# A change to a kernel

A Trainium2 kernel in Tile. Each change is traced through the code before it is run; then its result is given, and at the end why.

## The inputs

From the reference program:

~~~python
kernel_name = 'mk_gnn_resnorm_d1_gnn_r8_b42399'
_drawn_inputs = setup_inputs
def setup_inputs(seed: int=0):
    np.random.seed(seed)
    _w = jnp.asarray
    def _rec_inputs():
        import jax
        import jax.numpy as jnp
        _gk = jax.random.key(seed)
        x = -0.000202 + 1 * jax.random.normal(jax.random.fold_in(_gk, 1), (12500, 128), jnp.float32)
        _s = jax.random.randint(jax.random.fold_in(_gk, 2), (200000,), 0, 12500, jnp.int32)
        _d = jax.random.randint(jax.random.fold_in(_gk, 3), (200000,), 0, 12500, jnp.int32)
        _loop = jnp.arange(12500, dtype=jnp.int32)
        src = jnp.concatenate([_s, _d, _loop])
        dst = jnp.concatenate([_d, _s, _loop])
        _o = jnp.argsort(dst, stable=True)
        src = src[_o]
        dst = dst[_o]
        return (x, src, dst)
    x, src, dst = _rec_inputs()
    def _L0_gnn_setup():
        import jax, jax.numpy as jnp
        import numpy as np
        N_NODES = 6250
        N_EDGES = 100000
        IN_FEAT = 128
        OUT_FEAT = 128
        key = jax.random.key(seed)
        ks = jax.random.split(key, 9)
        s = 1.0 / np.sqrt(IN_FEAT)
        return {'x': jax.random.normal(ks[0], (N_NODES, IN_FEAT), dtype=jnp.float32), 'src': jax.random.randint(ks[1], (N_EDGES,), 0, N_NODES), 'dst': jax.random.randint(ks[2], (N_EDGES,), 0, N_NODES), 'W1': jax.random.uniform(ks[3], (IN_FEAT, OUT_FEAT), jnp.float32, -s, s), 'b1': jax.random.uniform(ks[4], (OUT_FEAT,), jnp.float32, -s, s), 'W2': jax.random.uniform(ks[5], (OUT_FEAT, 1), jnp.float32, -s, s), 'b2': jax.random.uniform(ks[6], (1,), jnp.float32, -s, s), 'W4': jax.random.uniform(ks[7], (IN_FEAT, OUT_FEAT), jnp.float32, -s, s), 'b4': jax.random.uniform(ks[8], (OUT_FEAT,), jnp.float32, -s, s)}
    _L0_gnn_all = _L0_gnn_setup()
    _L0_gnn_in = {k: v for k, v in _L0_gnn_all.items() if k in ('W1', 'b1', 'W2', 'b2', 'W4', 'b4')}
    del _L0_gnn_all
    return {'x': x, 'src': src, 'dst': dst, 'L0_gnn_W1': _L0_gnn_in['W1'], 'L0_gnn_b1': _L0_gnn_in['b1'], 'L0_gnn_W2': _L0_gnn_in['W2'], 'L0_gnn_b2': _L0_gnn_in['b2'], 'L0_gnn_W4': _L0_gnn_in['W4'], 'L0_gnn_b4': _L0_gnn_in['b4']}
def setup_inputs(seed=0):
    import zlib
    import numpy as np
    out = dict(_drawn_inputs(seed))
    spreads = {}
    factors = {'L0_gnn_b1': 26.638}
    for name, (base, spread) in spreads.items():
        noise = np.random.default_rng([zlib.crc32(name.encode()), seed]).standard_normal(out[name].shape)
        drawn = base * np.exp(spread * noise) if base else spread * noise
        out[name] = jnp.asarray(drawn.astype(out[name].dtype))
    for name, factor in factors.items():
        out[name] = (out[name] * factor).astype(out[name].dtype)
    return out
~~~

## The kernel

This version passes the check below. Parts that the changes do not touch are left out, as marked.

~~~python
from contextlib import ExitStack, contextmanager
import concourse.bass as bass
import concourse.tile as tile
from concourse import mybir
from concourse.bass import IndirectOffsetOnAxis, ds
from concourse.masks import make_identity
from concourse._compat import with_exitstack
# ... lines 8 to 13 stand in the diff
SP = mybir.EngineType.SP
P = 128
D = 128
K = 8
BE = K * P
SUB = 2
WB = 96
SW = 41
AW = 130
G = 4
TC = 8
TG = 7
NZ = 10
AHEAD = 4
# ... lines 28 to 33 stand in the diff
    ctx: ExitStack,
    tc: tile.TileContext,
    x: bass.AP,
    src: bass.AP,
    dst: bass.AP,
    W1: bass.AP,
    b1: bass.AP,
    W2: bass.AP,
    b2: bass.AP,
    W4: bass.AP,
    b4: bass.AP,
    out: bass.AP,
):
# ... lines 47 to 58 stand in the diff
        t = max(1, (N - n0) // P)
        p_ = min(P, (N - n0) // t)
        chunks.append((n0, p_, t))
        n0 += p_ * t
# ... lines 63 to 100 stand in the diff
    for name, v in (("b1_r", b1), ("w2_r", W2), ("b4_r", b4)):
        rows[name] = const.tile([P, D], F32, name=name)
        nc.sync.dma_start(
            rows[name], bass.AP(tensor=v.tensor, offset=v.offset, ap=[[0, P], [1, D]]))
    b4_r, b1_r, w2_r = rows["b4_r"], rows["b1_r"], rows["w2_r"]
    b2_c = const.tile([P, 1], F32, name="b2_c")
    nc.sync.dma_start(b2_c, bass.AP(tensor=b2.tensor, offset=b2.offset, ap=[[0, P], [1, 1]]))
    nc.sync.dma_start(wts[:, 1, :], W4)
    ident_b = const.tile([P, P], BF16, name="ident_b")
    iota_row = const.tile([P, P], F32, name="iota_row")
    nc.gpsimd.iota(iota_row, pattern=[[1, P]], base=0, channel_multiplier=0,
                   allow_small_or_imprecise_dtypes=True)
    iota_p = const.tile([P, 1], F32, name="iota_p")
    nc.gpsimd.iota(iota_p, pattern=[[0, 1]], base=0, channel_multiplier=1,
                   allow_small_or_imprecise_dtypes=True)
    lag = const.tile([P, P], F32, name="lag")
    nc.gpsimd.iota(lag, pattern=[[-1, P]], base=0, channel_multiplier=1,
                   allow_small_or_imprecise_dtypes=True)
    wneg = const.tile([P, D], F32, name="wneg")
    eps_c = const.tile([P, 1], F32, name="eps_c")
    nc.vector.memset(eps_c, EPS)
    ones_r = const.tile([1, P], F32, name="ones_r")
# ... lines 123 to 136 stand in the diff
            return c
        ge = [at_least(f"ge{i}", i * SW) for i in range(4)]
        eb = [at_least(f"eb{i}", 3 * SW + i) for i in range(1, 4)]
        m12 = const.tile([P, 1], F32, name="m12")
        nc.vector.tensor_sub(m12, ge[3], ge[1])
        m2 = const.tile([P, 1], F32, name="m2")
        nc.vector.tensor_sub(m2, ge[3], ge[2])
        one_c = const.tile([P, 1], F32, name="one_c")
        nc.vector.tensor_sub(one_c, ge[3], eb[2])
        place_c = const.tile([P, 1], F32, name="place_c")
        nc.vector.tensor_add(place_c, ge[1], ge[2])
        nc.vector.tensor_scalar(place_c, place_c, -float(SW), None, op0=OP.mult)
        nc.vector.tensor_add(place_c, place_c, iota_p)
        nc.vector.scalar_tensor_tensor(place_c, ge[3], -4.0 * N, place_c, op0=OP.mult, op1=OP.add)
        yb_buf = [const.tile([P, D], F32, name=f"yb{i}") for i in range(2)]
        bh = const.tile([P, D], BF16, name="bh")
        b1_s = const.tile([P, D], F32, name="b1_s")
        e_c = const.tile([P, 1], F32, name="e_c")
        nc.vector.memset(b1_s, 0.0)
        for i in range(3):
            nc.vector.tensor_copy(bh, b1_r)
            nc.vector.tensor_scalar(e_c, iota_p, float(WB + i), None, op0=OP.is_equal)
            nc.vector.scalar_tensor_tensor(b1_s, bh, e_c, b1_s, op0=OP.mult, op1=OP.add)
# ... lines 160 to 162 left out
        behind = const.tile([P, P], F32, name="behind")
        nc.vector.memset(behind, -4.0)
        for i in range(3):
            nc.vector.tensor_copy(behind[:WB, i * SW:(i + 1) * SW], lag[:WB, :SW])
        at = behind[WB:, 3 * SW:3 * SW + 3]
        nc.vector.tensor_scalar(at, lag[WB:, 3 * SW:3 * SW + 3], float(WB - 3 * SW), 4.25,
                                op0=OP.is_equal, op1=OP.mult)
        nc.vector.tensor_scalar(at, at, -4.0, None, op0=OP.add)
        return place_c, one_c, m12, m2, yb_buf, behind
    wx_buf = [const.tile([P, K, AW], F32, name=f"wx{i}") for i in range(3)]
    for t in wx_buf:
        nc.vector.memset(t[:, :, D + 1:], 1.0)
# ... lines 175 to 191 stand in the diff
    base_c = const.tile([P, NK, SUB], F32, name="base_c")
    base_cs = base_c.rearrange("p b h -> p (b h)")
# ... lines 194 to 200 stand in the diff
        nc.vector.tensor_scalar(base_b[:, b0:b1_], base_r[:, c0:c1:SUB], float(N - WB), None,
                                op0=OP.min)
        nc.vector.tensor_copy(base_f[:, c0:c1], base_r[:, c0:c1])
        pb = ps.tile([P, G, P], F32, name="pw").rearrange("p g d -> p (g d)")[:, :c1 - c0]
        nc.tensor.matmul(pb, ones_r, base_f[:, c0:c1], start=True, stop=True)
        first = first_c[:, c0:c1]
        nc.vector.tensor_copy(first, pb)
        for h in range(SUB):
            nc.vector.tensor_scalar(base_c[:, b0:b1_, h], first[:, ::SUB], float(N - WB), None,
                                    op0=OP.min)
        nc.vector.tensor_scalar(first, first, float(N - SW), None, op0=OP.min)
        nc.vector.tensor_sub(far[:, c0:c1], first, base_cs[:, c0:c1])
        nc.vector.memset(far[WB:, c0:c1], 0.25)
        lo = max(b0, 1)
        nc.vector.tensor_sub(step_c[:, lo:b1_], base_c[:, lo:b1_, 0], base_c[:, lo - 1:b1_ - 1, 0])
    def check_bases():
        nc.vector.tensor_copy(bad[:, 0:1], base_c[:, 0:1, 0])
        nc.vector.tensor_scalar(bad[:, 1:2], base_c[:, NK - 1:, 0], -1.0, float(N - WB),
                                op0=OP.mult, op1=OP.add)
        nc.vector.tensor_reduce(bad[:, 2:3], step_c, AX.X, OP.max)
        nc.vector.tensor_scalar(bad[:, 2:3], bad[:, 2:3], -float(WB), None, op0=OP.add)
        nc.vector.tensor_reduce(bad[:, 3:4], step_c, AX.X, OP.min)
        nc.vector.tensor_scalar(bad[:, 3:4], bad[:, 3:4], -1.0, None, op0=OP.mult)
    checked = [4]
    def check(t, width):
        c = checked[0]
        checked[0] += 2
        n = t.shape[0]
        nc.vector.tensor_reduce(bad[:n, c:c + 1], t, AX.XY, OP.max)
        nc.vector.tensor_reduce(bad[:n, c + 1:c + 2], t, AX.XY, OP.min)
        nc.vector.tensor_scalar(bad[:n, c:c + 1], bad[:n, c:c + 1], -float(width - 1), None,
# ... lines 232 to 289 stand in the diff
        name="ps_h", bufs=2, space=bass.MemoryType.PSUM
    ) as ps_h, tc.tile_pool(
        name="ps_l", bufs=1, space=bass.MemoryType.PSUM
    ) as ps_l:
        parts, blocks = {}, {}
# ... lines 295 to 298 left out
        def table_load(c):
# ... lines 300 to 302 left out
            xt = xt[:, h % 2 * BE:(h % 2 + 1) * BE].rearrange("p (t d) -> p t d", d=D)
# ... lines 304 to 306 left out
        def table_chunk(c, xt):
            n0, np_, m = chunks[c]
            zt = zbuf[NX + c % 3]
            py = ps_h.tile([P, K, D], F32, name="ph")
            for g0 in range(0, m, G):
                g = min(G, m - g0)
                px = ps_l.tile([P, G, P], F32, name="pd" if g0 else "pw")
                for j in range(g):
                    nc.tensor.transpose(px[:, j, :np_], xt[:np_, g0 + j, :], ident[:np_, :np_])
                xT = tp.tile([P, G, P], F32, name="txT")
                nc.scalar.activation(xT[:, :g, :np_], px[:, :g, :np_], AF.Copy)
                for j in range(g):
                    pe = nc.tensor.matmul(py[:np_, g0 + j, :], xT[:, j, :np_], wts[:, 0, :],
                                          start=True, stop=True)
            dve = nc.vector.tensor_copy(zt[:np_, :m, :D], py[:np_, :m, :])
            act = nc.scalar.activation(zt[:np_, :m, D:], xt[:np_, :m, :], AF.Copy)
# ... lines 323 to 326 left out
        def after(instructions):
            with ExitStack() as stack:
                for i in instructions:
                    stack.enter_context(tc.issue_after(i.ins))
                yield
        def load_block(b):
            base = nc.values_load(base_b[0:1, b:b + 1], engines=[SP], min_val=0, max_val=N - WB,
                                  skip_runtime_bounds_check_because="base_b is at most N - WB")
            xw = wp.tile([P, D], F32, name="xw", bufs=5)
            nc.sync.dma_start(xw[:WB], x[ds(base, WB), :])
            blocks[b] = {"base": base, "xw": xw}
        def window(b):
            d = blocks[b]
            pw = ps_l.tile([P, G, P], F32, name="pw")[:, 0, :]
            nc.tensor.transpose(pw[:, :WB], d["xw"][:WB], ident[:WB, :WB])
            xwT = wp.tile([P, P], F32, name="xwT", bufs=4)
            nc.scalar.activation(xwT[:, :WB], pw[:, :WB], AF.Copy)
            pw = ps_l.tile([P, G, P], F32, name="pw")[:, 0, :]
            nc.tensor.matmul(pw[:WB], xwT[:, :WB], wts[:, 0, :], start=True, stop=True)
            yb = yb_buf[b % 2]
            nc.scalar.activation(yb[:WB], pw[:WB], AF.Copy)
            ns = min(SUB, NS - b * SUB)
            py = ps_l.tile([P, G, P], F32, name="pw")[:, :ns, :]
            for h in range(ns):
                pick = wp.tile([P, P], F32, name="pick")
                nc.vector.tensor_scalar(pick[:YB], behind[:YB],
                                        far[:YB, b * SUB + h:b * SUB + h + 1], None,
                                        op0=OP.is_equal)
                nc.tensor.matmul(py[:, h, :], pick[:YB], yb[:YB], start=True, stop=True)
            yh = wp.tile([P, SUB, D], BF16, name="yh")
            nc.scalar.activation(yh[:, :ns, :], py, AF.Copy)
            nc.vector.scalar_tensor_tensor(py, yh[:, :ns, :], m12, py, op0=OP.mult, op1=OP.add)
            ym = wp.tile([P, SUB, D], BF16, name="ym")
            nc.scalar.activation(ym[:, :ns, :], py, AF.Copy)
            y3 = wp.tile([P, SUB, D], BF16, name="y3")
            nc.vector.scalar_tensor_tensor(y3[:, :ns, :], ym[:, :ns, :], m2, py,
                                           op0=OP.mult, op1=OP.add)
# ... lines 364 to 372 stand in the diff
            parts[s] = {"oh": oh}
        def spread_y(s):
            d = parts[s]
            b, h = divmod(s, SUB)
            d["ph"] = ps_h.tile([P, K, D], F32, name="ph")
            for k in range(tiles(s) if s >= NH else 0):
                nc.tensor.matmul(d["ph"][:, k, :], d["oh"][:, k, :], blocks[b]["y3"][:, h, :],
# ... lines 380 to 389 stand in the diff
            b, h = divmod(s, SUB)
            for k0 in range(0, K, G):
                px = ps_l.tile([P, G, P], F32, name="pw")
                for j in range(G):
                    nc.tensor.transpose(px[:, j, :], rows_of(s)[:, k0 + j, :], ident)
                xT = tp.tile([P, G, P], F32, name="txT")
                nc.scalar.activation(xT, px, AF.Copy)
                for j in range(G):
                    ph = d["ph"][:, k0 + j, :]
                    nc.tensor.matmul(ph, d["oh"][:, k0 + j, :], blocks[b]["y3"][:, h, :],
                                     start=True, stop=False)
                    nc.tensor.matmul(ph, xT[:, j, :], wneg, start=False, stop=True)
        def weights(s):
            n = tiles(s)
            d = parts[s]
            zs = rows_of(s)
            xs = zs if s < NH else zs[:, :, D:]
            wx = wx_buf[s % 3]
            h = wp.tile([P, K, D], F32, name="h")
# ... lines 409 to 422 stand in the diff
            for k in range(n):
                scaled = nc.scalar.activation(wx[:, k, :D], xs[:, k, :], AF.Copy,
                                              scale=wx[:, k, D:D + 1])
            return summed, scaled
        def add_up(s):
            n = tiles(s)
            d = parts.pop(s)
            b, h = divmod(s, SUB)
            bd = blocks[b]
            if h == 0:
                bd["pa"] = ps_l.tile([P, AW], F32, name="pa")
                if carry[0] is not None:
                    sh = wp.tile([P, P], F32, name="sh")
                    nc.vector.tensor_scalar(sh[:WB, :WB], lag[:WB, :WB], step_c[:WB, b:b + 1],
                                            None, op0=OP.is_equal)
                    nc.tensor.matmul(bd["pa"][:WB], sh[:WB, :WB], carry[0][:WB],
                                     start=True, stop=False)
            end = h == SUB - 1 or s == NS - 1
            if end:
                bd["pu"] = ps_l.tile([P, G, P], F32, name="pw")[:, 0, :]
                nc.tensor.matmul(bd["pu"][:WB], ones_r[:, :WB], b4_r[0:1, :],
                                 start=True, stop=False)
                nc.tensor.matmul(bd["pu"][:WB], bd["xwT"][:, :WB], wts[:, 1, :],
                                 start=False, stop=True)
            for k in range(n):
                nc.tensor.matmul(bd["pa"][:WB], d["ow"][:, k, :], wx_buf[s % 3][:, k, :],
                                 start=h == 0 and k == 0 and carry[0] is None,
                                 stop=end and k == n - 1)
            if end:
                total(b)
        def total(b):
            d = blocks.pop(b)
# ... lines 455 to 472 stand in the diff
            nc.vector.bn_aggr(mv[:WB, i, :], st[:WB])
            of.append(d["base"])
            left = NK - 1 - b
            if len(of) == LB or (left < 12 and len(of) == 2 and left != 2) or left in (0, 1, 3):
                m = len(of)
                sd = wp.tile([P, LB], F32, name="sd")
                rooted[0] = nc.scalar.activation(
                    sd[:WB, :m], mv[:WB, :m, 1], AF.Sqrt, bias=eps_c[:WB])
                nc.vector.reciprocal(sd[:WB, :m], sd[:WB, :m])
                ready.extend((base, v[:WB, j, :], mv[:WB, j, 0:1], sd[:WB, j:j + 1])
                             for j, base in enumerate(of))
                batch.clear()
            for _ in range(min(1 if left >= 12 else 3, len(ready))):
                base, vb, mean, rstd = ready.pop(0)
                o = wp.tile([P, D], F32, name="o", bufs=4)
                nc.vector.tensor_scalar(o[:WB], vb, mean, rstd, op0=OP.subtract, op1=OP.mult)
                nc.sync.dma_start(out[ds(base, WB), :], o[:WB])
            assert left or not ready
        def fetch(b):
            if b < NK:
                load_block(b)
        xts, done = [], []
        def chunk():
# ... lines 496 to 511 stand in the diff
        while len(done) < len(chunks):
            chunk()
# ... lines 514 to 524 stand in the diff
            one_hot(0)
            spread_y(0)
# ... lines 527 to 537 stand in the diff
                fetch(s // SUB + 2)
                if s + SUB < NS:
                    window(s // SUB + 1)
            if s + 1 < NS:
                spread_y(s + 1)
            if s < NS - 1:
                one_hot_w(s)
            if s == NS - 2:
                one_hot_w(s + 1)
            if s < NS:
                weighted = weights(s)
            if s + 2 < NS:
                one_hot(s + 2)
            if s > 1:
                with after(weighted if s == NS else [rooted[0]] if s > NS else []):
                    add_up(s - 2)
    bad_i = const.tile([P, 1], I32, name="bad_i")
    with tc.tile_pool(name="post_ps", bufs=1, space=bass.MemoryType.PSUM) as pps:
        one = const.tile([P, 1], F32, name="one")
        nc.vector.tensor_reduce(one, bad, AX.X, OP.max)
        pb = pps.tile([P, P], F32, name="pb2")
        nc.tensor.transpose(pb, one.to_broadcast([P, P]), ident)
        nc.vector.tensor_reduce(one, pb, AX.X, OP.max)
# ... lines 561 to 572 stand in the diff
    groups = [(t, min(TG, NF - t), P) for t in range(0, NF, TG)]
    if N % P:
        groups.append((NF, 1, N % P))
    with tc.tile_pool(name="g_dram", bufs=1, space=bass.MemoryType.DRAM) as dram:
        z = dram.tile([NR, 2 * D], F32, name="z")
        acc = dram.tile([NR, AW], F32, name="acc")
        with tc.tile_pool(name="g_pre", bufs=1) as ep:
            ZW = 3 * AW
            zero = ep.tile([P, ZW], F32, name="zero")
            nc.vector.memset(zero, 0.0)
            acc_flat = acc.rearrange("(p r) c -> p (r c)", p=P)
            for c in range(0, NR // P * AW, ZW):
                c1 = min(c + ZW, NR // P * AW)
                nc.scalar.dma_start(acc_flat[:, c:c1], zero[:, :c1 - c])
            for r in range(N, NR, P):
                n = min(P, NR - r)
                nc.scalar.dma_start(z[r:r + n, :], zero[:n, :2 * D])
        with tc.tile_pool(name="g_tab", bufs=2) as tp, tc.tile_pool(
            name="g_tab_ps", bufs=2, space=bass.MemoryType.PSUM
        ) as tps:
            for t0, nt, n in groups:
# ... lines 594 to 600 left out
                for j in range(nt):
                    px = tps.tile([P, P], F32, name="gpx")
                    nc.tensor.transpose(px[:, :n], xs[:n, j, :], ident[:n, :n])
                    xT = tp.tile([P, P], F32, name="gxT")
                    nc.scalar.activation(xT[:, :n], px[:, :n], AF.Copy)
                    py = tps.tile([P, D], F32, name="gpy")
                    nc.tensor.matmul(py[:n], xT[:, :n], wneg, start=True, stop=True)
                    nc.scalar.activation(ny[:n, j, :], py[:n], AF.Copy)
                nc.sync.dma_start(rows[:, :, :D], ny[:n, :nt, :])
        with tc.tile_pool(name="gen1", bufs=1) as g1, tc.tile_pool(
            name="gen", bufs=2
        ) as gp, tc.tile_pool(name="gen_ps", bufs=2, space=bass.MemoryType.PSUM) as gps:
            lower = g1.tile([P, P], F32, name="lower")
            nc.vector.tensor_scalar(lower, iota_row, iota_p, None, op0=OP.is_lt)
            spare = g1.tile([P, 1], F32, name="spare")
            nc.vector.tensor_scalar(spare, iota_p, float(N), None, op0=OP.add)
            b1_r = g1.tile([P, D], F32, name="b1_r")
            w2_r = g1.tile([P, D], F32, name="w2_r")
# ... lines 619 to 633 stand in the diff
                        nc.gpsimd.indirect_dma_start(
                            out=t[:n], out_offset=None, in_=z,
                            in_offset=IndirectOffsetOnAxis(ap=i[:n, k:k + 1], axis=0))
                    h = gp.tile([P, D], F32, name="gh")
                    nc.vector.tensor_sub(h[:n], zs[:n, :D], zd[:n, :D])
                    nc.vector.tensor_add(h[:n], h[:n], b1_r[:n])
                    hs = gp.tile([P, D], F32, name="ghs")
                    lg = gp.tile([P, 1], F32, name="glg")
                    nc.vector.scalar_tensor_tensor(
                        hs[:n], h[:n], 0.0, w2_r[:n], op0=OP.max, op1=OP.mult, accum_out=lg[:n])
                    m = gp.tile([P, AW], F32, name="gm")
                    nc.scalar.activation(m[:n, D:D + 1], lg[:n], AF.Sigmoid, bias=b2_c[:n])
                    nc.vector.memset(m[:n, D + 1:], 1.0)
                    nc.vector.tensor_scalar(m[:n, :D], zs[:n, D:], m[:n, D:D + 1], None,
                                            op0=OP.mult)
                    pd = gps.tile([P, P], F32, name="gpd")
                    nc.tensor.transpose(pd[:, :n], df[:n, k:k + 1].to_broadcast([n, P]),
                                        ident[:n, :n])
                    same = gp.tile([P, P], F32, name="gsame")
                    nc.vector.tensor_scalar(same[:n, :n], pd[:n, :n], df[:n, k:k + 1], None,
                                            op0=OP.is_equal)
                    pm = gps.tile([P, AW], F32, name="gpm")
                    nc.tensor.matmul(pm[:n], same[:n, :n], m[:n], start=True, stop=True)
                    a = gp.tile([P, AW], F32, name="ga")
                    nc.scalar.activation(a[:n], pm[:n], AF.Copy)
                    e = gp.tile([P, P], F32, name="ge")
                    c = gp.tile([P, 4], F32, name="gc")
                    nc.vector.scalar_tensor_tensor(
                        e[:n, :n], same[:n, :n], 1.0, lower[:n, :n], op0=OP.mult, op1=OP.mult,
                        accum_out=c[:n, 0:1])
                    nc.vector.tensor_scalar(c[:n, 1:2], c[:n, 0:1], 0.0, None, op0=OP.is_gt)
                    nc.vector.tensor_sub(c[:n, 2:3], spare[:n], df[:n, k:k + 1])
                    nc.vector.tensor_mul(c[:n, 3:4], c[:n, 1:2], c[:n, 2:3])
                    to = gp.tile([P, 1], I32, name="gto")
                    nc.vector.tensor_add(to[:n], c[:n, 3:4], df[:n, k:k + 1])
# ... lines 669 to 678 stand in the diff
            for t0, nt, n in groups:
                for j in range(nt):
                    r0 = (t0 + j) * P
                    a = fp.tile([P, AW], F32, name="fa")
# ... lines 683 to 686 left out
                    nc.tensor.transpose(px[:, :n], xs[:n], ident[:n, :n])
                    xT = fp.tile([P, P], F32, name="fxT")
                    nc.scalar.activation(xT[:, :n], px[:, :n], AF.Copy)
                    py = fps.tile([P, D], F32, name="fpy")
                    nc.tensor.matmul(py[:n], xT[:, :n], wts[:, 1, :], start=True, stop=True)
                    u = fp.tile([P, D], F32, name="fu")
                    nc.vector.tensor_add(u[:n], py[:n], b4_r[:n])
                    sw = fp.tile([P, 1], F32, name="fsw")
                    nc.vector.tensor_scalar(sw[:n], a[:n, D:D + 1], 1.0, None, op0=OP.add)
                    v = fp.tile([P, D], F32, name="fv")
                    nc.vector.scalar_tensor_tensor(
                        v[:n], xs[:n], sw[:n], a[:n, :D], op0=OP.mult, op1=OP.subtract)
                    nc.vector.scalar_tensor_tensor(
                        v[:n], u[:n], a[:n, D + 1:], v[:n], op0=OP.mult, op1=OP.add)
# ... lines 701 to 705 left out
                    nc.scalar.activation(sd[:n], mv[:n, 1:2], AF.Sqrt, bias=eps_c[:n])
                    nc.vector.reciprocal(sd[:n], sd[:n])
                    o = fp.tile([P, D], F32, name="fo")
                    nc.vector.tensor_scalar(
                        o[:n], v[:n], mv[:n, 0:1], sd[:n], op0=OP.subtract, op1=OP.mult)
                    nc.scalar.dma_start(out[r0:r0 + n, :], o[:n])
_INS = ['x', 'src', 'dst', 'L0_gnn_W1', 'L0_gnn_b1', 'L0_gnn_W2', 'L0_gnn_b2', 'L0_gnn_W4', 'L0_gnn_b4']
def kernel(**inputs):
# ... lines 714 to 718 left out
    for name in _INS:
        a = _np.ascontiguousarray(inputs[name])
        arrays[f"in_{name}_dram"] = a
        args.append(nc.dram_tensor(f"in_{name}_dram", a.shape, mybir.dt.from_np(a.dtype), kind="ExternalInput").ap())
    shape = tuple(inputs['x'].shape)
# ... lines 724 to 728 left out
~~~

## The check

Each version is built for the chip and then run in the instruction-level simulator with its race detector on. The run must end, and the outputs must be finite and agree with the reference within bounds. A version can fail by a data race, a semaphore race, a deadlock, NaN or inf, wrong values, a read of memory that it has not written, or a refusal by the build. The simulator fills memory that was never written with NaN and refuses most reads of bytes that still belong to an earlier tile. Tile gives a tile its slot at its first write; tiles of one tag take their slots in the order in which the code first writes them, while other ready work may be reordered; a deadlock over slots is found when the kernel is built.

## Change 1, to the kernel above

~~~diff
--- before.py
+++ after.py
@@ -8,6 +8,7 @@
 F32 = mybir.dt.float32
 BF16 = mybir.dt.bfloat16
 I32 = mybir.dt.int32
+U16 = mybir.dt.uint16
 AF = mybir.ActivationFunctionType
 OP = mybir.AluOpType
 AX = mybir.AxisListType
@@ -28,6 +29,10 @@
 LB = 6
 NH = 8
 FIRST = P // K
+PLAIN = 2 * FIRST
+CE = 1050
+BIG = 1 << 16
+NOT = P
 EPS = 1e-5
 @with_exitstack
 def gnn_resnorm(
@@ -47,12 +52,13 @@
     nc = tc.nc
     N = x.shape[0]
     E = src.shape[0]
-    NB = E // BE
-    TAIL = E - NB * BE
-    NS = NB + (1 if TAIL else 0)
+    E1 = PLAIN * BE
+    NS = PLAIN - (E1 - E) // CE
+    NF = PLAIN + (E - E1) // CE
+    TAIL = E - E1 - (NF - PLAIN) * CE
     NK = -(-NS // SUB)
     KT = -(-TAIL // P)
-    RT = TAIL - (KT - 1) * P
+    assert NS == NF + 1 and TAIL <= BE and SUB == 2 and N < BIG
     chunks = [(n0, P, TC) for n0 in range(0, N - P * TC + 1, P * TC)]
     n0 = len(chunks) * P * TC
     while n0 < N:
@@ -63,38 +69,52 @@
     const = ctx.enter_context(tc.tile_pool(name="const", bufs=1))
     dram = ctx.enter_context(tc.tile_pool(name="dram", bufs=1, space=bass.MemoryType.DRAM))
     z = dram.tile([N, 2 * D], F32, name="z")
-    src_i = const.tile([P, K, NS], I32, name="src_i")
-    rel = const.tile([P, K, NS], F32, name="rel")
-    off = const.tile([P, K, NS], BF16, name="off")
-    sets = [(0, FIRST), (FIRST, P - FIRST)]
-    sets += [(s0, min(P, NS - s0)) for s0 in range(P, NS, P)]
-    ep = ctx.enter_context(tc.tile_pool(name="edges", bufs=2))
-    def load(eng, edges, s0, n):
-        t = ep.tile([P, BE], I32, name="e_i")
-        full = min(s0 + n, NB) - s0
+    ep = ctx.enter_context(tc.tile_pool(name="edges", bufs=1))
+    pp = ctx.enter_context(tc.tile_pool(name="placed", bufs=2))
+    sets = [(s0, min(P, NS - s0), min(P, NF - s0)) for s0 in range(PLAIN, NS, P)]
+    placed = {0: (const.tile([P, K, PLAIN], I32, name="src0"),
+                  const.tile([P, K, PLAIN], F32, name="rel0"),
+                  const.tile([P, K, PLAIN], BF16, name="off0"))}
+    def set_of(s):
+        s0 = 0 if s < PLAIN else PLAIN + (s - PLAIN) // P * P
+        return placed[s0], s - s0
+    def load_first(edges, s0):
+        t = const.tile([P, P], I32, name="f_i")
+        nc.sync.dma_start(
+            t, edges[s0 * BE:s0 * BE + P * P].rearrange("(p e) -> p e", e=P))
+        return t
+    def load(i):
+        s0, n, full = sets[i]
+        es = ep.tile([P, CE], I32, name="es")
+        ed = ep.tile([P, CE + 1], I32, name="ed")
+        e0 = E1 + (s0 - PLAIN) * CE
         if full < n:
-            nc.vector.memset(t[:n, :], 0)
-        eng.dma_start(
-            t[:full, :], edges[s0 * BE:(s0 + full) * BE].rearrange("(s e) -> s e", e=BE))
-        if full < n:
-            eng.dma_start(
-                t[full:n, :TAIL], edges[NB * BE:E].rearrange("(s e) -> s e", s=1))
-        return t
-    def load_first(edges):
-        t = const.tile([P, P], I32, name="f_i")
-        nc.sync.dma_start(t, edges[:P * P].rearrange("(p e) -> p e", e=P))
-        return t
-    src_f = load_first(src)
+            nc.vector.memset(es[:n, :], 0)
+            nc.vector.memset(ed[:n, :], N)
+        for t, edges, m in ((es, src, CE), (ed, dst, CE + 1)):
+            nc.sync.dma_start(t[:full, :m], bass.AP(
+                tensor=edges.tensor, offset=edges.offset + e0, ap=[[CE, full], [1, m]]))
+            if full < n:
+                nc.sync.dma_start(
+                    t[full:n, :TAIL], edges[E - TAIL:E].rearrange("(s e) -> s e", s=1))
+        bb = ep.tile([P, 1], I32, name="bb")
+        with nc.allow_non_contiguous_dma(reason="each block's first dst"):
+            nc.sync.dma_start(bb[:n], bass.AP(
+                tensor=dst.tensor, offset=dst.offset + e0, ap=[[SUB * CE, n // SUB], [0, SUB], [1, 1]]))
+        return es, ed, bb
+    src_f = load_first(src, 0)
     base_r = const.tile([1, NS], I32, name="base_r")
     def load_bases(c0, c1):
+        e0, step = (c0 * BE, BE) if c0 < PLAIN else (E1, CE)
         with nc.allow_non_contiguous_dma(reason="each part's first dst"):
             nc.sync.dma_start(base_r[:, c0:c1], bass.AP(
-                tensor=dst.tensor, offset=dst.offset + c0 * BE, ap=[[0, 1], [BE, c1 - c0]]))
+                tensor=dst.tensor, offset=dst.offset + e0, ap=[[0, 1], [step, c1 - c0]]))
     load_bases(0, FIRST)
     wts = const.tile([P, 2, D], F32, name="wts")
     nc.sync.dma_start(wts[:, 0, :], W1)
-    dst_f = load_first(dst)
-    load_bases(FIRST, NS)
+    dst_f = load_first(dst, 0)
+    load_bases(FIRST, PLAIN)
+    load_bases(PLAIN, NS)
     ident = const.tile([P, P], F32, name="ident")
     make_identity(nc, ident)
     rows = {}
@@ -123,14 +143,16 @@
     nc.vector.memset(ones_r, 1.0)
     cps = ctx.enter_context(tc.tile_pool(name="ps_c", bufs=1, space=bass.MemoryType.PSUM))
     fix = cps.tile([P, 512], F32, name="fix")
-    iota_f = fix[:, :WB].rearrange("p (o m) -> p o m", o=1)
-    w2_f = fix[:, P:2 * P].rearrange("p (o m) -> p o m", o=1)
+    iota_b = fix[:, :WB // 2].bitcast(BF16)
+    iota_f = iota_b.rearrange("p (o m) -> p o m", o=1)
+    own = fix[:, WB // 2:WB // 2 + D]
+    bits = fix[:, WB // 2 + D:].bitcast(U16)
+    w2_f = w2_r.rearrange("p (o m) -> p o m", o=1)
     YB = WB + 3
     def constants():
         nc.vector.tensor_copy(ident_b, ident)
         nc.vector.tensor_scalar_mul(wneg, wts[:, 0, :], -1.0)
-        nc.scalar.activation(fix[:, :WB], iota_row[:, :WB], AF.Copy)
-        nc.scalar.activation(fix[:, P:2 * P], w2_r, AF.Copy)
+        nc.scalar.activation(iota_b, iota_row[:, :WB], AF.Copy)
         def at_least(name, n, v=1.0):
             c = const.tile([P, 1], F32, name=name)
             nc.vector.tensor_scalar(c, iota_p, float(n), v, op0=OP.is_ge, op1=OP.mult)
@@ -175,17 +197,18 @@
     zbuf = [const.tile([P, K, 2 * D], F32, name=f"zbuf{i}") for i in range(NZ)]
     NX = NH // 2
     def tiles(s):
-        return K if s < NB else KT
+        return K if s < NF else KT
     def rows_of(s):
         if s < NH:
             t = zbuf[s // 2].rearrange("p k d -> p (k d)")[:, (s % 2) * BE:(s % 2 + 1) * BE]
             return t.rearrange("p (k d) -> p k d", d=D)
         return zbuf[(s - NH + NX) % NZ]
     def gather(s):
+        (src_i, _, _), i = set_of(s)
         for k in range(tiles(s)):
             nc.gpsimd.indirect_dma_start(
                 out=rows_of(s)[:, k, :], out_offset=None, in_=z if s >= NH else x,
-                in_offset=IndirectOffsetOnAxis(ap=src_i[:, k, s:s + 1], axis=0))
+                in_offset=IndirectOffsetOnAxis(ap=src_i[:, k, i:i + 1], axis=0))
     base_b = const.tile([1, NK], I32, name="base_b")
     base_f = const.tile([1, NS], F32, name="base_f")
     first_c = const.tile([P, NS], F32, name="first_c")
@@ -194,7 +217,7 @@
     far = const.tile([P, NS], F32, name="far")
     step_c = const.tile([P, NK], F32, name="step_c")
     nc.vector.memset(step_c[:, 0:1], 0.0)
-    bad = const.tile([P, 4 + 16 * len(sets)], F32, name="bad")
+    bad = const.tile([P, 12 + 10 * len(sets)], F32, name="bad")
     nc.vector.memset(bad, 0.0)
     def bases(c0, c1, ps):
         b0, b1_ = c0 // SUB, -(-c1 // SUB)
@@ -232,58 +255,103 @@
                                 op0=OP.add)
         nc.vector.tensor_scalar(bad[:n, c + 1:c + 2], bad[:n, c + 1:c + 2], -1.0, None,
                                 op0=OP.mult)
-    def spread(t, s0, n):
-        return t[:, s0:s0 + n].rearrange("p (o s) -> p o s", o=1).to_broadcast([P, G, n])
-    def turn(t, n, ps):
-        f = ep.tile([P, BE], F32, name="e_f", bufs=1)
-        nc.scalar.activation(f[:n, :], t[:n, :], AF.Copy)
-        for k0 in range(0, K, G):
-            pt = ps.tile([P, G, P], F32, name="pw")
-            for j in range(G):
-                k = k0 + j
-                nc.tensor.transpose(pt[:, j, :n], f[:n, k * P:(k + 1) * P], ident[:n, :n])
-            yield k0, pt[:, :, :n]
-    def place_src(i, ps, t):
-        s0, n = sets[i]
-        for k0, pt in turn(t, n, ps):
-            nc.scalar.activation(src_i[:, k0:k0 + G, s0:s0 + n], pt, AF.Copy)
-    def place_dst(i, ps, t):
-        s0, n = sets[i]
-        for k0, pt in turn(t, n, ps):
-            o = ep.tile([P, G, P], F32, name="o_f")
-            nc.vector.tensor_tensor(o[:, :, :n], pt, spread(first_c, s0, n), op=OP.subtract)
-            r = rel[:, k0:k0 + G, s0:s0 + n]
-            nc.vector.tensor_tensor(r, pt, spread(base_cs, s0, n), op=OP.subtract)
-            nc.scalar.activation(off[:, k0:k0 + G, s0:s0 + n], o[:, :, :n], AF.Copy)
-            full = min(s0 + n, NB) - s0
-            for t_, width in ((r, WB), (o[:, :, :n], SW)):
-                check(t_[:, :, :full], width)
-                if full < n:
-                    whole = min(max(KT - 1 - k0, 0), G)
-                    if whole:
-                        check(t_[:, :whole, full:], width)
-                    if k0 <= KT - 1 < k0 + G:
-                        check(t_[:RT, whole:whole + 1, full:], width)
     def first_turned(t, ps):
-        f = ep.tile([P, P], F32, name="f_f")
+        f = const.tile([P, P], F32, name="f_f")
         nc.scalar.activation(f, t, AF.Copy)
         pt = ps.tile([P, G, P], F32, name="pw")[:, 0, :]
         nc.tensor.transpose(pt, f, ident)
         return pt.rearrange("p (s k) -> p k s", k=K)
-    def place_first_src(ps):
-        return nc.scalar.activation(src_i[:, :, :FIRST], first_turned(src_f, ps), AF.Copy)
-    def place_first_dst(ps):
-        pt = first_turned(dst_f, ps)
+    def place_first_src(s0, ps, t):
+        return nc.scalar.activation(placed[0][0][:, :, s0:s0 + FIRST], first_turned(t, ps), AF.Copy)
+    def place_first_dst(s0, ps, t):
+        pt = first_turned(t, ps)
         def spread_k(t):
-            t = t[:, :FIRST].rearrange("p (o s) -> p o s", o=1)
+            t = t[:, s0:s0 + FIRST].rearrange("p (o s) -> p o s", o=1)
             return t.to_broadcast([P, K, FIRST])
-        o = ep.tile([P, K, FIRST], F32, name="f_o")
+        o = const.tile([P, K, FIRST], F32, name="f_o")
         nc.vector.tensor_tensor(o, pt, spread_k(first_c), op=OP.subtract)
-        r = rel[:, :, :FIRST]
+        r = placed[0][1][:, :, s0:s0 + FIRST]
         nc.vector.tensor_tensor(r, pt, spread_k(base_cs), op=OP.subtract)
-        nc.scalar.activation(off[:, :, :FIRST], o, AF.Copy)
+        nc.scalar.activation(placed[0][2][:, :, s0:s0 + FIRST], o, AF.Copy)
         check(r, WB)
         check(o, SW)
+    def place(i, ps, es, ed, bb):
+        s0, n, full = sets[i]
+        es, ed, bb = es[:n], ed[:n], bb[:n]
+        v = nc.vector
+        c = ep.tile([P, 6], F32, name="col")[:n]
+        d0, nxt = ed[:, 0:1], ed[:, CE:]
+        v.tensor_scalar(c[:, 0:1], d0, -float(BIG), float(NOT * BIG), op0=OP.mult, op1=OP.add)
+        v.tensor_scalar(c[:, 1:2], d0, -float(N - SW), 0.0, op0=OP.add, op1=OP.max)
+        v.tensor_scalar(c[:, 1:2], c[:, 1:2], -float(NOT), None, op0=OP.add)
+        v.tensor_scalar(c[:, 2:3], bb, float(N - WB), float(NOT), op0=OP.min, op1=OP.add)
+        v.tensor_sub(c[:, 2:3], d0, c[:, 2:3])
+        v.tensor_sub(c[:, 3:4], nxt, d0)
+        b = bad[:n, 12 + 10 * i:22 + 10 * i]
+        v.tensor_scalar(b[:, 0:1], c[:, 3:4], -float(SW - 1), None, op0=OP.add)
+        v.tensor_scalar(b[:full, 1:2], c[:full, 3:4], -1.0, float(CE - BE), op0=OP.mult, op1=OP.add)
+        v.tensor_scalar(b[:, 2:3], c[:, 2:3], -1.0, -float(NOT), op0=OP.mult, op1=OP.add)
+        v.scalar_tensor_tensor(b[:full, 3:4], c[:full, 2:3], float(NOT - WB + 1), c[:full, 3:4],
+                               op0=OP.add, op1=OP.add)
+        yield
+        t = ep.tile([P, CE], F32, name="et")[:n]
+        nc.scalar.activation(t, ed[:, :CE], AF.Identity, scale=float(BIG), bias=c[:, 0:1])
+        C = CE // 3
+        for j in range(3):
+            at = slice(j * C, (j + 1) * C)
+            step = ps.tile([P, G, P], F32, name="pw").rearrange("p g d -> p (g d)")[:n, :C]
+            v.tensor_sub(step, ed[:, j * C + 1:(j + 1) * C + 1], ed[:, at])
+            q = ep.tile([P, C], F32, name="eq")[:n]
+            v.tensor_sub(q, es[:, at], ed[:, at])
+            yield
+            v.tensor_mul(q, q, step)
+            v.scalar_tensor_tensor(t[:, at], step, 0.0, t[:, at], op0=OP.is_equal, op1=OP.mult)
+            nc.scalar.activation(step, step, AF.Square, accum_out=b[:, 4 + j:5 + j])
+            nc.scalar.activation(q, q, AF.Square, accum_out=b[:, 7 + j:8 + j])
+            yield
+        v.tensor_add(b[:, 4:5], b[:, 4:5], b[:, 5:6])
+        v.tensor_add(b[:, 4:5], b[:, 4:5], b[:, 6:7])
+        v.tensor_sub(b[:, 4:5], b[:, 4:5], c[:, 3:4])
+        v.memset(b[:, 5:7], 0.0)
+        w = ep.tile([P, CE], I32, name="ew0")[:n]
+        v.tensor_add(w, t, es)
+        yield
+        H = CE // 2
+        def half(w, h):
+            return w.bitcast(U16).rearrange("p (e h) -> p e h", h=2)[:, :, h]
+        for r in range(SW.bit_length()):
+            u = ep.tile([P, CE], I32, name=f"ew{1 - r % 2}")[:n]
+            m = 1 << r
+            for c0, c1, c2 in ((0, H, H + m), (H, CE - m, CE)):
+                bit = bits[:n, :c2 - c0]
+                v.tensor_scalar(bit, half(w, 1)[:, c0:c2], r, 1,
+                                op0=OP.logical_shift_right, op1=OP.bitwise_and)
+                v.scalar_tensor_tensor(u[:, c0:c2], bit, 0.0, w[:, c0:c2],
+                                       op0=OP.is_equal, op1=OP.mult)
+                yield
+                v.copy_predicated(u[:, c0:c1], bit[:, m:m + c1 - c0], w[:, c0 + m:c1 + m])
+                yield
+            w = u
+        o = ep.tile([P, CE + 1], F32, name="ed")[:n]
+        nc.scalar.activation(o[:, :BE], half(w, 1)[:, :BE], AF.Identity, bias=c[:, 1:2])
+        t = ep.tile([P, CE], F32, name="et")[:n]
+        nc.scalar.activation(t[:, :BE], half(w, 1)[:, :BE], AF.Identity, bias=c[:, 2:3])
+        yield
+        src_i = pp.tile([P, K, P], I32, name="src_i")
+        rel = pp.tile([P, K, P], F32, name="rel")
+        off = pp.tile([P, K, P], BF16, name="off")
+        f = ep.tile([P, CE], F32, name="es")[:n]
+        nc.scalar.activation(f[:, :BE], half(w, 0)[:, :BE], AF.Copy)
+        yield
+        for e, to in ((f, src_i), (t, rel), (o, off)):
+            for k0 in range(0, K, G):
+                pt = ps.tile([P, G, P], F32, name="pw")
+                for j in range(G):
+                    nc.tensor.transpose(pt[:, j, :n], e[:, (k0 + j) * P:(k0 + j + 1) * P],
+                                        ident[:n, :n])
+                nc.scalar.activation(to[:, k0:k0 + G, :n], pt[:, :, :n], AF.Copy)
+                yield
+        placed[s0] = src_i, rel, off
     with tc.manual_schedule(engines={SP}), tc.tile_pool(name="work", bufs=2) as wp, tc.tile_pool(
         name="tab", bufs=2
     ) as tp, tc.tile_pool(
@@ -364,9 +432,10 @@
             d.update(y3=y3, xwT=xwT)
         def one_hot(s):
             n = tiles(s)
+            (_, _, off), i = set_of(s)
             pd = ps_l.tile([P, K, P], BF16, name="pd")
             for k in range(n):
-                nc.tensor.transpose(pd[:, k, :], off[:, k, s:s + 1].to_broadcast([P, P]), ident_b)
+                nc.tensor.transpose(pd[:, k, :], off[:, k, i:i + 1].to_broadcast([P, P]), ident_b)
             oh = wp.tile([P, K, P], BF16, name="oh")
             nc.vector.tensor_scalar(oh[:, :n, :], pd[:, :n, :], place_c, one_c,
                                     op0=OP.is_equal, op1=OP.max)
@@ -380,10 +449,11 @@
                                  start=True, stop=True)
         def one_hot_w(s):
             n = tiles(s)
+            (_, rel, _), i = set_of(s)
             ow = wp.tile([P, K, WB], F32, name="ow", bufs=4)
             nc.vector.tensor_tensor(
                 ow[:, :n, :], iota_f.to_broadcast([P, n, WB]),
-                rel[:, :n, s:s + 1].to_broadcast([P, n, WB]), op=OP.is_equal)
+                rel[:, :n, i:i + 1].to_broadcast([P, n, WB]), op=OP.is_equal)
             parts[s]["ow"] = ow
         def both(s):
             d = parts[s]
@@ -409,14 +479,12 @@
             if s < NH:
                 both(s)
                 nc.vector.scalar_tensor_tensor(
-                    h, d["ph"], 0.0,
-                    w2_r.rearrange("p (o m) -> p o m", o=1).to_broadcast([P, K, D]),
-                    op0=OP.max, op1=OP.mult)
+                    h, d["ph"], 0.0, w2_f.to_broadcast([P, K, D]), op0=OP.max, op1=OP.mult)
             else:
-                nc.vector.tensor_sub(h[:, :n, :], d["ph"][:, :n, :], zs[:, :n, :D])
+                ph = d["ph"][:, :n, :]
+                nc.vector.tensor_sub(ph, ph, zs[:, :n, :D])
                 nc.vector.scalar_tensor_tensor(
-                    h[:, :n, :], h[:, :n, :], 0.0, w2_f.to_broadcast([P, n, D]),
-                    op0=OP.max, op1=OP.mult)
+                    h[:, :n, :], ph, 0.0, w2_f.to_broadcast([P, n, D]), op0=OP.max, op1=OP.mult)
             lg = wp.tile([P, K], F32, name="lg")
             summed = nc.vector.tensor_reduce(lg[:, :n], h[:, :n, :], AX.X, OP.add)
             nc.scalar.activation(wx[:, :n, D], lg[:, :n], AF.Sigmoid, bias=b2_c)
@@ -455,18 +523,18 @@
             a = wp.tile([P, AW], F32, name="a")
             nc.scalar.activation(a[:WB], d["pa"][:WB], AF.Copy)
             carry[0] = a
-            sw = wp.tile([P, 1], F32, name="sw")
-            nc.scalar.activation(sw[:WB], a[:WB, D:D + 1], AF.Copy, bias=1.0)
-            own = fix[:WB, (2 + b % 2) * P:(3 + b % 2) * P]
-            nc.scalar.activation(own, d["xw"][:WB], AF.Copy, scale=sw[:WB])
+            sw = wp.tile([P, 2], F32, name="sw")
+            nc.scalar.activation(sw[:WB], a[:WB, D:], AF.Copy, bias=1.0)
+            deg = sw[:WB, 1:] if b * SUB >= PLAIN else a[:WB, D + 1:]
+            nc.scalar.activation(own[:WB], d["xw"][:WB], AF.Copy, scale=sw[:WB, 0:1])
             if not batch:
                 batch.append((wp.tile([P, LB, D], F32, name="v"),
                               wp.tile([P, LB, 2], F32, name="mv"), []))
             v, mv, of = batch[0]
             i = len(of)
-            nc.vector.tensor_sub(v[:WB, i, :], own, a[:WB, :D])
+            nc.vector.tensor_sub(v[:WB, i, :], own[:WB], a[:WB, :D])
             nc.vector.scalar_tensor_tensor(
-                v[:WB, i, :], d["pu"][:WB], a[:WB, D + 1:], v[:WB, i, :],
+                v[:WB, i, :], d["pu"][:WB], deg, v[:WB, i, :],
                 op0=OP.mult, op1=OP.add)
             st = wp.tile([P, nc.vector.BN_STATS_DIM], F32, name="st")
             nc.vector.bn_stats(st[:WB], v[:WB, i, :])
@@ -496,16 +564,16 @@
             c = len(done)
             xts.extend(table_load(i) for i in range(len(xts), min(c + 3, len(chunks))))
             done.append(table_chunk(c, xts[c]))
-        placed = place_first_src(ps_l)
+        first = place_first_src(0, ps_l, src_f)
         for s in range(AHEAD):
             gather(s)
-        with after([placed]):
+        with after([first]):
             chunk()
             chunk()
         with after(done[0]):
             bases(0, FIRST, ps_l)
         with after(done[1]):
-            place_first_dst(ps_l)
+            place_first_dst(0, ps_l, dst_f)
             place_c, one_c, m12, m2, yb_buf, behind = constants()
         fetch(0)
         fetch(1)
@@ -514,11 +582,12 @@
         with after(done[7]):
             bases(FIRST, NS, ps_l)
             check_bases()
+            place_first_src(FIRST, ps_l, src_f)
+            place_first_dst(FIRST, ps_l, dst_f)
         turns = {}
-        for i in range(1, len(sets)):
-            s = max(0, sets[i][0] - 2 * P // 3 - AHEAD) if i > 1 else 0
-            turns[s] = (i, src, place_src)
-            turns[s + 3] = (i, dst, place_dst)
+        for i, (s0, _, _) in enumerate(sets):
+            turns[PLAIN // 4 if i == 0 else s0 - P + AHEAD] = i
+        steps = iter(())
         edges = {}
         with after(done[9]):
             window(0)
@@ -527,11 +596,12 @@
             one_hot(1)
         for s in range(NS + 2):
             if s in turns:
-                i, e, f = turns[s]
-                edges[s + 5] = f, i, load(nc.sync, e, *sets[i])
+                edges[s + 3] = turns[s], load(turns[s])
             if s in edges:
-                f, i, t = edges.pop(s)
-                f(i, ps_l, t)
+                i, loaded = edges.pop(s)
+                steps = place(i, ps_l, *loaded)
+            for _ in range(4 if s < PLAIN else 1):
+                next(steps, None)
             if s + AHEAD < NS:
                 gather(s + AHEAD)
             if s % SUB == 0:
@@ -561,12 +631,11 @@
         nc.vector.tensor_scalar(bad_i, one, 0.0, None, op0=OP.is_gt)
     flag = nc.values_load(bad_i[0:1, 0:1], min_val=0, max_val=1)
     with tc.If(flag > 0):
-        any_dst(tc, x, out, src_i, rel, base_cs, wneg, wts, b1, W2, b2_c, b4_r, ident,
-                iota_row, iota_p, eps_c, NB, NS, KT, RT)
-def any_dst(tc, x, out, src_i, rel, base_cs, wneg, wts, b1, W2, b2_c, b4_r, ident,
-            iota_row, iota_p, eps_c, NB, NS, KT, RT):
+        any_dst(tc, x, out, src, dst, wneg, wts, b1, W2, b2_c, b4_r, ident, iota_row, iota_p, eps_c)
+def any_dst(tc, x, out, src, dst, wneg, wts, b1, W2, b2_c, b4_r, ident, iota_row, iota_p, eps_c):
     nc = tc.nc
     N = x.shape[0]
+    E = src.shape[0]
     NT = -(-N // P)
     NF = N // P
     NR = (NT + 1) * P
@@ -619,15 +688,17 @@
             for t, v in ((b1_r, b1), (w2_r, W2)):
                 nc.sync.dma_start(
                     t, bass.AP(tensor=v.tensor, offset=v.offset, ap=[[0, P], [1, D]]))
-            def block(s, ns):
+            def block(e0, n_k, n_p):
+                n_e = n_k * n_p
+                si = gp.tile([P, K], I32, name="gsi")
+                di = gp.tile([P, K], I32, name="gdi")
+                with nc.allow_non_contiguous_dma(reason="an edge to a partition"):
+                    for t, edges in ((si, src), (di, dst)):
+                        nc.sync.dma_start(
+                            t[:n_p, :n_k], edges[ds(e0, n_e)].rearrange("(k p) -> p k", p=n_p))
                 df = gp.tile([P, K], F32, name="gdf")
-                nc.vector.tensor_scalar(df, rel[:, :, s].rearrange("p k b -> p (k b)"),
-                                        base_cs[:, s], None, op0=OP.add)
-                di = gp.tile([P, K], I32, name="gdi")
-                nc.vector.tensor_copy(di, df)
-                si = gp.tile([P, K], I32, name="gsi")
-                nc.vector.tensor_copy(si, src_i[:, :, s].rearrange("p k b -> p (k b)"))
-                for k, n in enumerate(ns):
+                nc.vector.tensor_copy(df[:n_p, :n_k], di[:n_p, :n_k])
+                for k, n in enumerate([n_p] * n_k):
                     zs = gp.tile([P, 2 * D], F32, name="gzs")
                     zd = gp.tile([P, 2 * D], F32, name="gzd")
                     for t, i in ((zs, si), (zd, di)):
@@ -669,10 +740,13 @@
                     nc.gpsimd.indirect_dma_start(
                         out=acc, out_offset=IndirectOffsetOnAxis(ap=to[:n, :1], axis=0),
                         in_=a[:n], in_offset=None, compute_op=OP.add)
-            with tc.For_i(0, NB, 1) as s:
-                block(ds(s, 1), [P] * K)
-            if NS > NB:
-                block(ds(NB, 1), [P] * (KT - 1) + [RT])
+            whole = E // BE * BE
+            with tc.For_i(0, whole, BE) as e:
+                block(e, K, P)
+            if (E - whole) // P:
+                block(whole, (E - whole) // P, P)
+            if E % P:
+                block(E - E % P, 1, E % P)
         with tc.tile_pool(name="g_fin", bufs=2) as fp, tc.tile_pool(
             name="g_fin_ps", bufs=2, space=bass.MemoryType.PSUM
         ) as fps:
~~~

### Trace

1. The diff, in order.
- Constants: `U16`, `PLAIN = 32`, `CE = 1050`, `BIG`, `NOT = 128`; new `E1`, `NS`, `NF`, `TAIL`.
- `src_i`, `rel`, `off` go from whole-kernel tiles to `placed` sets: `src0/rel0/off0` for parts 0 to 31, and pool `placed` (bufs=2) afterwards. Pool `edges` goes to bufs=1 with tags `es`, `ed`, `bb`, `col`, `et`, `eq`, `ew0`, `ew1`.
- `load_first(edges, s0)` gains an offset; both calls pass 0. Tag `f_i` in `const`, bufs=1.
- `load_bases` uses two steps, BE and CE.
- `fix` (one PSUM bank) is recut: bf16 iota, `own`, U16 `bits`. `w2_f` becomes an SBUF view.
- `gather`, `one_hot`, `one_hot_w` index through `set_of`.
- `turn`, `place_src`, `place_dst` go away; generator `place` comes in.
- `first_turned` and `place_first_dst`: `f_f` and `f_o` move from `ep` (bufs=2) to `const` (bufs=1).
- `weights`: the subtraction is done in place in PSUM. `total`: `sw` has two columns, with `deg` and one `own`.
- Main flow: second `place_first_src/dst(FIRST, ...)` after `check_bases()`; `steps` is advanced inside the loop.
- `any_dst` reads `src` and `dst` itself.

2. Sizes. E = 2*200000 + 12500 = 412500 and E1 = 32768. (E1-E)//1050 = -379732//1050 = -362, so NS = 394. NF = 32 + 361 = 393 and TAIL = 379732 - 379050 = 682. The assertion `NS == NF + 1 and TAIL <= BE` holds; KT = 6 and NK = 197. Sets are (32,128,128), (160,128,128), (288,106,105). n is even each time, so `n // SUB` times 2 covers the `bb` rows.

3. Does `ed`, one element longer than a part, run past `dst`? The last full part is 392: it starts at 32768 + 360*1050 = 410768 and reads 1051 elements, to 411819, below 412500. The tail row has its unread columns filled with N by the memset. This closes.

4. Does the squeeze lose edges? The high half of `t` is dst - d0 + 128, zeroed where `step` is nonzero, that is on each destination's last edge, which is its self loop because the sort is stable and loops come last. The shift an edge needs is the number of loops before it, dst - d0, and 128 is bit 7, outside the six rounds. Round m clears moved elements with `is_equal` on the bit and writes `u[c] = w[c+m]`. At m = 32 the first slice is (0, 525, 557), within the 672 U16 elements of `bits` (336 words); the second is (525, 1018, 1050). In `total`, `deg` adds the dropped loop back from part 32 on. At 33 edges a node a part holds about 32 loops and needs 26; otherwise `b[:, 1]` raises the flag. The arithmetic closes.

5. Tags reused in `place`. `o` takes tag `ed` after the last read of `ed` in the j loop and in `c`. The second `et` follows `v.tensor_add(w, t, es)`, and `f` takes `es` after the same add. `ew0`/`ew1` alternate: r=1 writes `ew0`, last read in r=0. Each later tile is written after the earlier one's last reader in the code, so these waits can end.

6. Narrow writes in PSUM. `nc.scalar.activation(iota_b, ...)` writes bf16 from ScalarE and `v.tensor_scalar(bit, ...)` writes uint16 from VectorE. The Trainium skill's PSUM page says writes from these engines must have a 4-byte dtype, that the back end applies this at static addresses, and that a ScalarE 2-byte write loses elements on trn2. Whether this build applies that rule is not settled by the printed lines. The H risk stays open.

7. Operands. `v.tensor_sub(step, ed, ed)` has SBUF inputs. `tensor_mul(q, q, step)`, `tensor_sub(ph, ph, zs)` and `copy_predicated(u, bit, w)` each have one PSUM tensor. `scalar_tensor_tensor(h, ph, 0.0, w2_f)` now has `ph` in PSUM and `w2_f` in SBUF. At most one PSUM input each; this closes.

8. Space. The old placed arrays and `edges` pool took about 50 KiB a partition. The new take about 22 KiB (`edges`), 20 KiB (`placed`), 2.5 KiB (`src0/rel0/off0`) and 1 KiB of `f_f`, `f_o`. No growth.

9. Parts 16 to 31: which edges do they hold? The new calls are `place_first_src(FIRST, ps_l, src_f)` and `place_first_dst(FIRST, ps_l, dst_f)`. The only loads are `src_f = load_first(src, 0)` and `dst_f = load_first(dst, 0)`: 16384 edges, parts 0 to 15. No `load_first(..., FIRST)` exists. Parts 16 to 31 would therefore receive the edges of parts 0 to 15. The destinations minus `first_c[:, 16:32]` would be negative, `check` would raise `bad`, and `any_dst`, which reloads its own edges, would rewrite `out`. So this alone need not give wrong values.

10. What does that reuse do to slots? Both `load_first` calls run the same line, `t = const.tile([P, P], I32, name="f_i")`, in a pool of bufs=1, so `src_f` and `dst_f` share one slot. Before the change the only reader of `src_f` was the early `place_first_src(ps_l)`; after it the slot was free and `dst_f` could be loaded. Now `src_f` has a second reader, the `nc.scalar.activation(f, t, AF.Copy)` inside `place_first_src(FIRST, ...)`. A tile's release depends on all its accessors, so the DMA that fills `dst_f` waits for that activation.

11. Can that activation run before `dst_f` arrives? Its output is `f_f`, in `const` with bufs=1. The code writes `f_f` four times: src at 0, dst at 0, src at FIRST, dst at FIRST. Tiles of one tag are first written in code order, so the third cannot be written before the second has been written and released. The second is the copy of `dst_f` in `place_first_dst(0, ps_l, dst_f)`. The loop is: load of `dst_f` -> release of `src_f` -> third `f_f` -> second `f_f` -> load of `dst_f`.

12. Does another order escape? Reordering other ready work cannot help, since every edge is a slot or data dependency and none depends on timing. A second path binds too: the transposes in `first_turned` use tag `pw` of `ps_l`, bufs=1, also in code order, and the `window` and `both` work that takes `pw` in between needs the first placed destinations. The cycle holds on every schedule.

13. Remaining places. `gather` at s+4 = 160 needs `placed[160]`; set 1 is due at s = 160 - 128 + 4 = 36, is loaded there, begins at 39 and gets one step per trip. From 39 to 156 there are about 117 trips against roughly 42 yields. Set 0 begins at s = 11 with four steps per trip, and finishes near s = 22, before part 32 is gathered at s = 28. These close.

14. Weighing. The slot cycle over `f_i` and `f_f` is certain and is found when the kernel is built. The stale edges of step 9 would be met only in a run. The narrow PSUM writes of step 6 could be refused earlier, while instructions are being made, but the printed lines do not establish that. The forecast is a deadlock at build: the second read of `src_f` keeps the one `f_i` slot that `dst_f` must have first.

Verdict before the run: it deadlocks (chance of passing: 4 in 100).

### Result

The version deadlocked.

~~~text
DeadlockException: Deadlock detected!
Tile f_i_76 (needed by I-77, InstDMACopy from kernel.py::83) is waiting for a slot of tag 'f_i' (without tag= or offset=, a tile's tag is its name) of pool 'const' (bufs=1); all of that tag's slots are held by f_i_70.
Tile pd_438 (needed by I-439, InstMatmult from kernel.py::383) is waiting for a slot of tag 'pd' (without tag= or offset=, a tile's tag is its name) of pool 'ps_l' (bufs=1); all of that tag's slots are held by pd_411.
Tile sh_1719 (needed by I-1720, InstTensorScalarPtr from kernel.py::504) is waiting for a slot of tag 'sh' (without tag= or offset=, a tile's tag is its name) of pool 'work' (bufs=2); all of that tag's slots are held by sh_1284, sh_1505.
If the tiles on a line above must be live at the same time, raise bufs= for their tag or give some of them another tag.
  line 799, in kernel: with tile.TileContext(nc) as tc:
~~~

## Trying a fix

Steps 9 to 12 found it: f_i_76 is `dst_f`, and f_i_70, `src_f`, is kept by the call at FIRST. The pd and sh lines name work likely stalled behind it. Parts 16 to 31 need their own loads, after the first readers.

~~~diff
--- before.py
+++ after.py
@@ -583,6 +583,6 @@
             bases(FIRST, NS, ps_l)
             check_bases()
-            place_first_src(FIRST, ps_l, src_f)
-            place_first_dst(FIRST, ps_l, dst_f)
+            place_first_src(FIRST, ps_l, load_first(src, FIRST))
+            place_first_dst(FIRST, ps_l, load_first(dst, FIRST))
         turns = {}
         for i, (s0, _, _) in enumerate(sets):
~~~

The single `f_i` slot now serves four tiles, each read once, in the order of the `f_f` copies, so the cycle is gone. Loads from edge 16384 give parts 16 to 31 their own edges. No space is added. The two new DMAs join the manually ordered SP queue, traced after the table loads; for its slot each waits only for an earlier-traced copy. The narrow PSUM writes and the generator's held `pw` tiles remain the risk, but a pass is likelier. Chance of passing: 77 in 100.

The patched version was refused by the build.

~~~text
DOES NOT COMPILE: (Activation: I-335)Source Kernel "kernel:"File "kernel.py",line 155 [INTERNAL_ERROR] [NCC_IBIR311] Only Matmult and Memset instructions can write BF16 outputs to PSUM
[cut]
~~~

### A second try, on top of the first

The first fault is gone: no deadlock is reported, and the build now refuses a second fault that it hid, left open in step 6. The message, cut after its opening frames, names an Activation whose BF16 output is in PSUM. That is `nc.scalar.activation(iota_b, ...)`, since change 1 made `iota_b` a BF16 bitcast of `fix`. The same slip stands at `bits`: `v.tensor_scalar(bit, ...)` writes U16 into `fix`, against the 4-byte rule on the Trainium skill's PSUM page. A repair must give F32 iota in PSUM and keep 2-byte bits out of it. F32 iota and `own` take 96 + 128 of 512 words; 557 bits of 4 bytes would not fit in the other 288. So the bits belong in SBUF, where U16 is legal.

~~~diff
--- before.py
+++ after.py
@@ -144,8 +144,7 @@
     cps = ctx.enter_context(tc.tile_pool(name="ps_c", bufs=1, space=bass.MemoryType.PSUM))
     fix = cps.tile([P, 512], F32, name="fix")
-    iota_b = fix[:, :WB // 2].bitcast(BF16)
-    iota_f = iota_b.rearrange("p (o m) -> p o m", o=1)
-    own = fix[:, WB // 2:WB // 2 + D]
-    bits = fix[:, WB // 2 + D:].bitcast(U16)
+    iota_f = fix[:, :WB].rearrange("p (o m) -> p o m", o=1)
+    own = fix[:, WB:WB + D]
+    bits = const.tile([P, CE // 2 + SW], U16, name="bits")
     w2_f = w2_r.rearrange("p (o m) -> p o m", o=1)
     YB = WB + 3
@@ -153,5 +152,5 @@
         nc.vector.tensor_copy(ident_b, ident)
         nc.vector.tensor_scalar_mul(wneg, wts[:, 0, :], -1.0)
-        nc.scalar.activation(iota_b, iota_row[:, :WB], AF.Copy)
+        nc.scalar.activation(fix[:, :WB], iota_row[:, :WB], AF.Copy)
         def at_least(name, n, v=1.0):
             c = const.tile([P, 1], F32, name=name)
~~~

Neither narrow write reaches PSUM now. `iota_f` is again F32, as in the passing kernel. `bits` holds 566 elements for the widest 557 and adds 1132 bytes a partition, within the few KiB that step 8 leaves. The predicated copy now takes mask and data from SBUF, both from partition 0. Other refusals of the new mixed-width operands, or a wrong value in the squeeze, could still show, but a pass is likelier. Chance of passing: 77 in 100.

The patched version passed the check.

The run confirms that both patches together build and pass (the patched version was not run on a chip). Moving `bits` to SBUF follows from the write-dtype rule, but no run tested that hunk alone. The first forecast's "after the table loads" rests partly on left-out lines. The patch cures both faults. It gives up only the BF16 iota and the mask's place in PSUM. The second try's "A repair must give F32 iota in PSUM" is too strong: a BF16 iota in SBUF would keep the write-dtype rule as well.

## Why change 1 failed

The deadlock follows from the stated slot order: tiles of one tag are first written in code order, and a slot is free only after its tile's last reader. Before the change `src_f` had only the early reader. The `f_f` link comes from the code.

The second fault's rule is in the build's refusal: for BF16 outputs in PSUM it allows only Matmult and Memset. Before the change the iota there was F32, and no U16 bits existed.

On a chip. The build stops while the instructions are being ordered, so no program exists and nothing reaches a chip.

The trace in hindsight. The forecast of a deadlock was right. Steps 10 and 11 decided it.

Step 12 is false: "the `window` and `both` work that takes `pw` in between needs the first placed destinations". The printed order puts `window(0)` and all `weights` calls after `place_first_src(FIRST, ...)`; in between stand `bases(FIRST, ...)` and table chunks. A second path to the release is likely all the same, through those chunks: they take `pw` after `place_first_dst(0, ps_l, dst_f)`, and the activation that reads `src_f` again stands under `with after(done[7])`; the lines that return `done[7]` are left out.

Step 13's "roughly 42 yields" recounts to 40, which leaves its closing intact. Step 9's second fault, stale edges in parts 16 to 31, is mended by the patched version's own loads at FIRST.

Step 6's doubt is settled for the BF16 iota: this build refuses it. For the U16 bits no run settles it alone. Step 14 held that such a refusal could come "earlier, while instructions are being made"; for the BF16 write it came after the slot deadlock, which hid it.

To carry over. When a change adds a later reader to a tile whose slot a later tile of its tag must take, check whether the new reader must, through any data, slot or queue order, come after work that needs that later tile.
